# A change to a kernel

A Trainium2 kernel in raw Bass. Each change is traced through the code before it is run; then its result is given, and at the end why.

## The inputs

From the reference program:

~~~python
kernel_name = 'mk_decoder_preln_d4_seqx_r4_ed7d3e'
~~~

The reference program's inputs, by name, type and shape:

~~~text
x: float32 [16, 128, 256]
ctx_1024: float32 [16, 128, 256]
mask_BxS2_bf1: bool [16, 128]
L0_attn_Wq: float32 [768, 256]
L0_attn_bq: float32 [768]
L0_attn_gq: float32 [16]
L0_attn_bq_ln: float32 [16]
L0_attn_keys: float32 [32, 64, 16]
L0_attn_values: float32 [32, 64, 32]
L0_attn_Wres: float32 [32, 16]
L0_attn_bres: float32 [32]
L0_attn_Wmem: float32 [64, 32]
L0_attn_bmem: float32 [64]
L0_attn_Wo: float32 [256, 1024]
L0_attn_g_out: float32 [256]
L0_attn_b_out: float32 [256]
L0_xattn_Wk: float32 [256, 256]
L0_xattn_Wv: float32 [256, 256]
L0_xattn_bv: float32 [256]
L0_xattn_Wq: float32 [256, 256]
L0_xattn_bq: float32 [256]
L0_xattn_Wo: float32 [256, 256]
L0_xattn_bo: float32 [256]
L0_ffn_router_weight: float32 [32, 256]
L0_ffn_router_bias: float32 [32]
L0_ffn_gate_w: float32 [32, 128, 256]
L0_ffn_up_w: float32 [32, 128, 256]
L0_ffn_down_w: float32 [32, 256, 128]
L0_ffn_shared_gate_w: float32 [256, 256]
L0_ffn_shared_up_w: float32 [256, 256]
L0_ffn_shared_down_w: float32 [256, 256]
L1_attn_W_in: float32 [256, 1024]
L1_attn_conv_w: float32 [512, 1, 4]
L1_attn_conv_b: float32 [512]
L1_attn_W_xproj: float32 [512, 33]
L1_attn_W_dt: float32 [1, 512]
L1_attn_b_dt: float32 [512]
L1_attn_A_log: float32 [512, 16]
L1_attn_D: float32 [512]
L1_attn_W_out: float32 [512, 256]
L1_attn_norm_w: float32 [256]
L1_xattn_gm: float32 [256]
L1_xattn_bm: float32 [256]
L1_xattn_gl: float32 [256]
L1_xattn_bl: float32 [256]
L1_xattn_Wq: float32 [256, 1024]
L1_xattn_Wk: float32 [256, 1024]
L1_xattn_Wv: float32 [256, 1024]
L1_xattn_Wo: float32 [1024, 256]
L1_ffn_kernel: bfloat16 [256, 256]
L1_ffn_input_scale: float32 [1]
L1_ffn_kernel_scale: float32 [1]
L1_ffn_bias: bfloat16 [256]
L2_attn_Wq: float32 [256, 256]
L2_attn_Wk: float32 [256, 256]
L2_attn_Wv: float32 [256, 256]
L2_xattn_Wq: float32 [256, 256]
L2_xattn_bq: float32 [256]
L2_xattn_Wk: float32 [256, 256]
L2_xattn_bk: float32 [256]
L2_xattn_Wv: float32 [256, 256]
L2_xattn_bv: float32 [256]
L2_xattn_Wo: float32 [256, 256]
L2_xattn_bo: float32 [256]
L2_ffn_gate_W: float32 [256, 8]
L2_ffn_gate_b: float32 [8]
L2_ffn_W1: float32 [8, 256, 1024]
L2_ffn_b1: float32 [8, 1024]
L2_ffn_W2: float32 [8, 1024, 256]
L2_ffn_b2: float32 [8, 256]
L3_attn_w_in: float32 [256, 256]
L3_attn_b_in: float32 [256]
L3_attn_conv_w: float32 [256, 256, 3]
L3_attn_conv_b: float32 [256]
L3_attn_A_log: float32 [256, 16]
L3_attn_D: float32 [256]
L3_attn_w_B: float32 [16, 256]
L3_attn_b_B: float32 [16]
L3_attn_w_C: float32 [16, 256]
L3_attn_b_C: float32 [16]
L3_attn_w_d1: float32 [16, 256]
L3_attn_b_d1: float32 [16]
L3_attn_w_d2: float32 [256, 16]
L3_attn_b_d2: float32 [256]
L3_attn_w_out: float32 [256, 256]
L3_attn_b_out: float32 [256]
L3_xattn_Wq: float32 [256, 256]
L3_xattn_bq: float32 [256]
L3_xattn_Wkv: float32 [256, 512]
L3_xattn_bkv: float32 [512]
L3_xattn_Wproj: float32 [256, 256]
L3_xattn_bproj: float32 [256]
L3_ffn_wi: float32 [1024, 256]
L3_ffn_bi: float32 [1024]
L3_ffn_wo: float32 [256, 1024]
L3_ffn_bo: float32 [256]
L3_ffn_lora_A: float32 [8, 16, 256]
L3_ffn_lora_B: float32 [8, 1024, 16]
L3_ffn_gate_w: float32 [8, 256]
L3_ffn_gate_b: float32 [8]
~~~

## The kernel

This version passes the check below. Parts that the changes do not touch are left out, as marked.

~~~python
from contextlib import ExitStack
import numpy as np
import concourse.bass as bass
from concourse import mybir
F32 = mybir.dt.float32
BF16 = mybir.dt.bfloat16
FP8 = mybir.dt.float8e4
U32 = mybir.dt.uint32
U8 = mybir.dt.uint8
ALU = mybir.AluOpType
ACT = mybir.ActivationFunctionType
AX = mybir.AxisListType
P = 128
D = 256
KC = D // P
NSEQ = 16
GROUP = 4
NGROUP = NSEQ // GROUP
GT = GROUP * P
BANK = 512
# ... lines 21 to 25 left out
        self.totals, self.sem, self.num, self.per, self.base = totals, sem, num, per, totals.get(num, 0)
    def up(self, by=1):
        self.totals[self.num] = self.totals.get(self.num, 0) + by
        return self.sem, by
    def at(self, turn, part=None):
        return self.sem, self.base + turn * self.per + (self.per if part is None else part + 1)
class Fills:
    def __init__(self, s, name, banks, by):
        self.banks, self.by = banks, by
        self.full = s.flag(name + "_full")
        self.gone = {e: s.flag(f"{name}_emptied_{e}") for e in sorted(set(by))}
    def bank(self, n):
        return self.banks[n % len(self.banks)]
    def filled(self, n):
        return self.full.at(n)
    def done(self, n):
        return self.gone[self.by[n % len(self.by)]].up()
    def emptied(self, n):
        e = self.by[n % len(self.by)]
        rounds, left = divmod(n, len(self.by))
        return self.gone[e].at(rounds * self.by.count(e) + self.by[:left + 1].count(e) - 1)
    def before(self, n):
        return [self.emptied(n - len(self.banks))] if n >= len(self.banks) else []
class Planned(Fills):
    def __init__(self, s, name, banks, plan):
        super().__init__(s, name, banks, [e for _, e in plan])
        self.number = {what: n for n, (what, _) in enumerate(plan)}
    def __getitem__(self, what):
        return self.number[what]
# ... lines 55 to 57 left out
        self.twins = [ctx.enter_context(nc.psum_tensor(f"bank{n}", [P, 2, BANK], F32)) for n in range(4)]
        self.banks = [twin[:, n, :] for twin in self.twins for n in range(2)]
# ... lines 60 to 71 left out
        at = self.low
# ... lines 73 to 81 left out
    def __init__(self, c, name, wanted, side, early=()):
        self.c, self.name, self.side, self.early = c, name, side, early
# ... lines 84 to 89 left out
        at = self.c.low if self.side == "low" else self.c.high - self.size
# ... lines 91 to 125 left out
        self.at, self.end = c.low + low, c.high - high
        self.sems = []
    def sb(self, name, shape, dt=F32):
        at = self.at
        self.at += size_of(shape, dt)
        assert self.at <= self.end, (self.name, name, self.at, self.end)
        return self.c.nc.alloc_sbuf_tensor_at(f"{self.name}_{name}", shape, dt, offset=at)
    def flag(self, name, per=1):
# ... lines 134 to 156 left out
    def stats(self, n, x):
        dve, mv = self.c.nc.vector, self.mv[n % self.sets]
        if n >= self.sets:
            dve.wait_ge(*self.normed.at(n - self.sets))
        for b in range(self.rows):
            t = dve.bn_stats(self.bn[:, b, :], x(b))
        t.then_inc(*self.sums.up())
        dve.wait_ge(*self.sums.at(n))
        for b in range(self.rows):
            t = dve.bn_aggr(mv[:, b, :], self.bn[:, b, :])
        t.then_inc(*self.moments.up())
    def root(self, n):
        pool, mv, rs = self.c.nc.gpsimd, self.mv[n % self.sets], self.rs[n % self.sets]
        pool.wait_ge(*self.moments.at(n))
        pool.tensor_tensor(rs[:, :], mv[:, :, 1], self.c.eps[:, 0:1].broadcast_to([P, self.rows]), ALU.add).then_inc(*self.shifted.up())
        pool.wait_ge(*self.shifted.at(n))
        pool.tensor_tensor(rs[:, :], rs[:, :], self.c.mhalf[:, 0:1].broadcast_to([P, self.rows]), ALU.pow).then_inc(*self.inverse.up())
    def apply(self, n, x, out):
        dve, mv, rs = self.c.nc.vector, self.mv[n % self.sets], self.rs[n % self.sets]
        dve.wait_ge(*self.inverse.at(n))
        for b in range(self.rows):
            dve.tensor_scalar(out(b), x(b), mv[:, b, 0:1], rs[:, b:b + 1], ALU.subtract, ALU.mult).then_inc(*self.normed.up())
# ... lines 179 to 181 left out
def taking_turns(main, ahead, every=1):
    for n, step in enumerate(main):
# ... lines 184 to 197 left out
    norm = Norm(c, s, "norm")
    xh, xT = s.sb("xh", [P, GROUP, D]), s.sb("xT", [P, KC, GT])
    cT = s.sb("cT", [P, KC, GT]) if cross else xT
    qT, kT = [s.sb(f"qT{n}", [P, KC, GT]) for n in range(2)], [s.sb(f"kT{n}", [P, KC, GT]) for n in range(2)]
    v = [s.sb(f"v{n}", [P, GROUP, D]) for n in range(2)]
    prob, pT, oT = s.sb("prob", [P, GROUP, P]), s.sb("pT", [P, GROUP, P]), s.sb("oT", [P, KC, GT])
    nmax, total, inv = s.sb("nmax", [P, GROUP]), s.sb("total", [P, GROUP]), s.sb("inv", [P, GROUP])
    if cross:
        bqs, bvs, shift = s.sb("bqs", [P, KC]), s.sb("bvs", [P, KC, P]), s.sb("shift", [P, D])
    front = Fills(s, "front", c.banks[0:4], "av")
# ... lines 208 to 212 left out
    flat = lambda t: t[:, :, :].rearrange("p b k -> p (b k)")
    row = lambda n: X[:, n, :]
# ... lines 215 to 239 left out
        elif what in ("qk0", "qk1"):
# ... lines 241 to 325 left out
        elif what in ("qk0", "qk1"):
# ... lines 327 to 375 left out
        elif what in ("qk0", "qk1"):
# ... lines 377 to 453 left out
    norm = Norm(c, s, "norm")
    xh, xT, cT = s.sb("xh", [P, GROUP, D]), s.sb("xT", [P, KC, GT]), s.sb("cT", [P, KC, GT])
# ... lines 456 to 460 left out
    pT = [[s.sb(f"pT{n}{j}", [P, 4, P]) for j in range(4)] for n in range(2)]
    top, inv, oT = s.sb("top", [P, 4, 4]), s.sb("inv", [P, KC, P]), [s.sb(f"oT{n}", [P, KC, P]) for n in range(2)]
# ... lines 463 to 466 left out
    row = lambda n: X[:, n, :]
# ... lines 468 to 474 left out
        ahead = []
# ... lines 476 to 494 left out
    side = Planned(s, "side", c.banks[7:8], [(step, emptier[step[0]][step[1] % len(emptier[step[0]])]) for step in order() if step[0] in emptier])
    score = [Fills(s, f"score{j}", [c.banks[j]], "a") for j in range(4)]
    flip = Fills(s, "flip", c.banks[4:6], "av")
    mix = Fills(s, "mix", c.banks[6:7], "v")
# ... lines 499 to 516 left out
        elif what in ("q", "k"):
# ... lines 518 to 592 left out
        at = side["turn", n]
# ... lines 594 to 599 left out
        at = side["value", n]
        engine.wait_ge(*side.filled(at))
        made = side.bank(at)[:, :].rearrange("p (b h r e) -> p b h r e", b=2, r=2, e=hd)
        to = v[g % 2][:, 2 * half:2 * half + 2, :, :].rearrange("p b (h r) e -> p b h r e", r=2)
# ... lines 604 to 704 left out
def perceiver(c, s, w, name, heads=16, hd=64):
    nc, X = c.nc, c.X
    pe, act, dve, pool = nc.tensor, nc.scalar, nc.vector, nc.gpsimd
    HB, UNITS = 8, 4 * NSEQ
# ... lines 709 to 714 left out
    qT, kT = [s.sb(f"qT{n}", [P, HB, P]) for n in range(2)], [s.sb(f"kT{n}", [P, HB, 2 * P]) for n in range(2)]
    v = [s.sb(f"v{n}", [P, 2, heads * hd]) for n in range(2)]
    masked, prob = [s.sb(f"masked{n}", [P, 4, 2 * P]) for n in range(2)], [s.sb(f"prob{n}", [P, 4, 2 * P]) for n in range(3)]
    low, total, inv = s.sb("low", [P, 2, 4]), s.sb("total", [P, 3, 4]), s.sb("inv", [P, 3, 4])
    pT = [s.sb(f"pT{n}", [P, 2, 2, P]) for n in range(4)]
    oT = [s.sb(f"oT{n}", [P, HB, P]) for n in range(2)]
# ... lines 721 to 724 left out
    row = lambda n: X[:, n, :]
# ... lines 726 to 734 left out
        ahead = []
# ... lines 736 to 762 left out
    side = Planned(s, "side", c.banks[7:8], [(step, emptier[step[0]][step[1] % len(emptier[step[0]])]) for step in order() if step[0] in emptier])
    score = [Fills(s, f"score{j}", c.banks[2 * j:2 * j + 2], "v") for j in range(2)]
# ... lines 765 to 865 left out
        at = side["k", n]
# ... lines 867 to 870 left out
        at = side["v", n]
# ... lines 872 to 1087 left out
def mamba_weights(name):
    NB = 4
# ... lines 1090 to 1093 left out
def mamba(c, s, w, name, taps=4):
    nc, X = c.nc, c.X
    pe, act, dve, pool = nc.tensor, nc.scalar, nc.vector, nc.gpsimd
    NB, PAD, LONG = 4, taps - 1 + P, 1e30
    norm = Norm(c, s, "norm")
    eps = s.sb("eps", [P, 1])
    power, grow, back = s.sb("power", [P, GROUP]), s.sb("grow", [P, GROUP]), s.sb("back", [P, GROUP])
    xn, xT, xi = s.sb("xn", [P, GROUP, D]), s.sb("xT", [P, KC, GT]), s.sb("xi", [P, NB, GROUP, PAD])
# ... lines 1102 to 1111 left out
    row = lambda n: X[:, n, :]
    halves = lambda t, half: t[:, 2 * half:2 * half + 2, :]
    by_sequence = lambda t: t.rearrange("p (b t) -> p b t", b=GROUP)
    def order():
# ... lines 1116 to 1122 left out
        ahead, behind = [], []
        for g in range(NGROUP):
            ahead = front(g + 1) if g + 1 < NGROUP else []
            for half in range(2):
                yield from scan.steps(2 * g + half, ahead, behind)
                behind = [("finish", 2 * g + half)] + ([("out", 2 * g), ("out", 2 * g + 1)] if half else [])
# ... lines 1129 to 1131 left out
    side = Planned(s, "side", c.banks[6:8], [(step, emptier[step[0]]) for step in order() if step[0] in emptier])
# ... lines 1133 to 1145 left out
        elif what in ("inner", "gate"):
# ... lines 1147 to 1156 left out
        elif what in ("project", "delta"):
# ... lines 1158 to 1166 left out
        elif what in ("spread", "sum"):
# ... lines 1168 to 1179 left out
    def scalar(what, n):
# ... lines 1181 to 1210 left out
        elif what == "silu":
            act.wait_ge(*convolved.at(4 * n + 3))
            act.wait_ge(*side.emptied(side["gate", 4 * n + 3]))
            flat = lambda t: t[:, :, :].rearrange("p m t -> p (m t)")
# ... lines 1215 to 1217 left out
        elif what == "delta":
            at = side[what, n]
            act.wait_ge(*side.filled(at))
            for half in range(2):
                if n >= 2 and half == 0:
                    act.wait_ge(*scan.scanned.at(16 * (2 * (n - 2) + 1) + 15))
                for m in range(2 * half, 2 * half + 2):
                    scale, bias = w["w_dt"][:, m:m + 1], w["cols"][:, m, taps + 1:taps + 2]
# ... lines 1226 to 1228 left out
        elif what == "step":
            g, half = divmod(n, 2)
            flat = halves(soft, half).rearrange("p m t -> p (m t)")
# ... lines 1232 to 1285 left out
        elif what in ("spread", "scan"):
# ... lines 1287 to 1339 left out
def sequence_ssm(c, s, w, name, taps=3, rank=16):
    nc, X = c.nc, c.X
    pe, act, dve, pool = nc.tensor, nc.scalar, nc.vector, nc.gpsimd
    PAD, LONG = P + taps - 1, 1e30
    norm, last = Norm(c, s, "norm"), Norm(c, s, "last")
    square, whole = s.sb("square", [P, GROUP]), s.sb("whole", [P, GROUP])
    grow, back = s.sb("grow", [P, GROUP]), s.sb("back", [P, GROUP])
    xn, xT, h0 = s.sb("xn", [P, GROUP, D]), s.sb("xT", [P, KC, GT]), s.sb("h0", [P, KC, GROUP, PAD])
# ... lines 1348 to 1360 left out
    row = lambda n: X[:, n, :]
    by_sequence = lambda t: t.rearrange("p (b t) -> p b t", b=GROUP)
    flat = lambda t: t[:, :, :].rearrange("p m t -> p (m t)")
    def order():
# ... lines 1365 to 1370 left out
        behind = []
        for g in range(NGROUP):
            ahead = front(g + 1) if g + 1 < NGROUP else []
            yield from scan.steps(g, ahead, behind)
            yield from behind
            behind = [("finish", g), ("back", 2 * g), ("back", 2 * g + 1), ("last", g), ("out", 2 * g), ("out", 2 * g + 1)]
# ... lines 1377 to 1379 left out
    side = Planned(s, "side", c.banks[6:8], [(step, emptier[step[0]]) for step in order() if step[0] in emptier])
    def tensor(what, n):
        if what in emptier:
# ... lines 1383 to 1415 left out
        elif what in ("project", "rank"):
# ... lines 1417 to 1425 left out
        elif what in ("spread", "sum"):
# ... lines 1427 to 1561 left out
        elif what in ("spread", "scan"):
# ... lines 1563 to 1642 left out
def lora(c, s, w, name, experts=8, ff=1024, rank=16):
    nc, X = c.nc, c.X
    pe, act, dve, pool = nc.tensor, nc.scalar, nc.vector, nc.gpsimd
    FC = ff // P
    norm = Norm(c, s, "norm")
    xh, xT = s.sb("xh", [P, GROUP, D]), [s.sb(f"xT{n}", [P, KC, GT]) for n in range(2)]
# ... lines 1649 to 1656 left out
    row = lambda n: X[:, n, :]
    wide = [P, GROUP, experts]
    def order():
# ... lines 1660 to 1664 left out
        for g in range(NGROUP):
            ahead = front(g + 1) if g + 1 < NGROUP else []
# ... lines 1667 to 1681 left out
    side = Planned(s, "side", c.banks[4:6], [(step, emptier[step[0]][step[1] % len(emptier[step[0]])]) for step in order() if step[0] in emptier])
# ... lines 1683 to 1685 left out
        if what in emptier:
# ... lines 1687 to 1697 left out
        elif what in ("gate", "down"):
# ... lines 1699 to 1735 left out
        at = side["turn", n]
# ... lines 1737 to 1858 left out
def fp8_linear(c, s, w, name):
# ... lines 1860 to 1862 left out
    norm = Norm(c, s, "norm")
# ... lines 1864 to 1870 left out
    xT, yb = [s.sb(f"xT{n}", [P, KC, GT], BF16) for n in range(2)], [s.sb(f"yb{n}", [P, GROUP, D], BF16) for n in range(2)]
    begun, cast, sized, widened, spilled, doubled, chosen, quantized = (s.flag(k) for k in ("begun", "cast", "sized", "widened", "spilled", "doubled", "chosen", "quantized"))
    biased, scaled, added = s.flag("biased"), s.flag("scaled", GROUP), s.flag("added")
    turn, out = Fills(s, "turn", c.banks[0:4], "a"), Fills(s, "out", c.banks[4:8], "a")
    row = lambda n: X[:, n, :]
# ... lines 1876 to 1919 left out
    def scalar(what, n):
        if what == "begin":
            act.wait_ge(*begun.at(1))
        elif what == "quantize":
            size, scale, value = quantized_from(n)
# ... lines 1925 to 1928 left out
            act.activation(pick[:, 0:size], value, ACT.Abs, scale=scale).then_inc(*sized.up())
# ... lines 1930 to 1935 left out
        elif what == "turn":
            for k in range(KC):
# ... lines 1938 to 1940 left out
                act.copy(xT[n % 2][:, k, :], turn.bank(KC * n + k)[:, 0:GT // 2].bitcast(BF16)).then_inc(*turn.done(KC * n + k))
        elif what == "out":
# ... lines 1943 to 1946 left out
            act.activation(yb[g % 2][:, b, :], out.bank(n)[:, 0:D], ACT.Copy, scale=prod[:, 0:1]).then_inc(*out.done(n))
    def vector(what, n):
        if what == "begin":
            dve.wait_ge(*w.ready)
            dve.tensor_copy(identb[:, :], c.ident[:, :]).then_inc(*begun.up())
# ... lines 1952 to 1961 left out
        elif what == "quantize":
            size, scale, value = quantized_from(n)
# ... lines 1964 to 1969 left out
            dve.tensor_scalar(small8[n % 2][:, 0:size], value, scale, None, ALU.mult, saturate=False).then_inc(*cast.up())
            dve.tensor_scalar(big8[:, 0:size], value, scale, 0.5, ALU.mult, ALU.mult, saturate=False).then_inc(*spilled.up())
# ... lines 1972 to 1994 left out
class Lists:
    def __init__(self, c, s, w, side, hot, one, experts, picks, tiles):
        self.c, self.w, self.side, self.hot, self.one = c, w, side, hot, one
        self.experts, self.picks, self.tiles = experts, picks, tiles
        E, cols = experts, NSEQ * picks
        self.held, self.full = s.sb("held", [P, NSEQ + 1, E]), s.sb("full", [P, E, NSEQ])
        self.counts, self.first, self.row0 = s.sb("counts", [P, E]), s.sb("first", [P, E + 1]), s.sb("row0", [P, E])
        self.slot, self.at, self.pos, self.tile = s.sb("slot", [P, NSEQ, E]), s.sb("at", [P, cols]), s.sb("pos", [P, cols]), s.sb("tile", [P, cols])
        self.marks, self.lane, self.token = s.sb("marks", [P, tiles]), s.sb("lane", [P, 1]), s.sb("token", [P, NSEQ])
        self.spot, self.mine = [s.sb(f"spot{n}", [P, P]) for n in range(4)], [s.sb(f"mine{n}", [P, picks, tiles]) for n in range(4)]
# ... lines 2005 to 2017 left out
    def begin(self, begun):
# ... lines 2019 to 2022 left out
        dve.tensor_tensor(self.spot[0][:, :], w["iota"][:, :], self.c.ident[:, :], ALU.mult).then_inc(*self.marked.up())
# ... lines 2024 to 2027 left out
    def hold(self, g, ready):
        pool = self.c.nc.gpsimd
        pool.wait_ge(*ready)
        for b in range(GROUP * g, GROUP * g + GROUP):
            if b:
                pool.wait_ge(*self.held_up.at(0, b - 1))
            pool.tensor_tensor(self.held[:, b + 1, :], self.held[:, b, :], self.hot[:, b, :], ALU.add).then_inc(*self.held_up.up())
    def tensor(self, what, n):
        pe, side, w, E = self.c.nc.tensor, self.side, self.w, self.experts
        if what == "rank":
            cols, rank, total = NSEQ * E, side["rank", 0], side["total", 0]
# ... lines 2039 to 2041 left out
            pe.matmul(side.bank(total)[:, 0:E], self.c.ones[:, :], self.held[:, NSEQ, :], start=True, stop=True).then_inc(*side.full.up())
            pe.matmul(side.bank(rank)[:, 0:cols], w["earlier"][:, :], self.hot[:, :, :].rearrange("p b e -> p (b e)"), start=True, stop=False)
            pe.matmul(side.bank(rank)[:, 0:cols], self.c.ones[:, :], self.held[:, 0:NSEQ, :].rearrange("p b e -> p (b e)"), start=False, stop=True).then_inc(*side.full.up())
        elif what == "owner":
# ... lines 2046 to 2049 left out
            pe.matmul(side.bank(at)[0:1, 0:self.tiles], self.owner[0:self.tiles, :], self.c.ident[0:self.tiles, 0:self.tiles], start=True, stop=True).then_inc(*side.full.up())
# ... lines 2051 to 2062 left out
    def vector(self, what, n):
        dve, side, w, E, picks = self.c.nc.vector, self.side, self.w, self.experts, self.picks
        if what == "slots":
            rank, total = side["rank", 0], side["total", 0]
            dve.wait_ge(*side.filled(total))
            dve.tensor_tensor(self.full[:, :, :], side.bank(total)[:, 0:E].unsqueeze(2).broadcast_to([P, E, NSEQ]),
                              self.marks[:, 0:NSEQ].unsqueeze(1).broadcast_to([P, E, NSEQ]), ALU.is_gt).then_inc(*side.done(total))
            dve.wait_ge(*side.emptied(total))
            dve.tensor_reduce(self.counts[:, :], self.full[:, :, :], AX.X, ALU.add).then_inc(*self.counted.up())
            dve.wait_ge(*self.counted.at(0, 0))
            dve.tensor_tensor_scan(self.first[:, 1:E + 1], self.c.ones[:, 0:E], self.counts[:, :], 0.0, ALU.mult, ALU.add).then_inc(*self.counted.up())
# ... lines 2074 to 2123 left out
class MemoryRows:
# ... lines 2125 to 2134 left out
    def loaded(self, n):
        return (self.first if n == 0 else self.few if n < 4 else self.rest).at(0)
# ... lines 2137 to 2142 left out
            sp.dma_start(self.c.X[8 * a:8 * a + 8, :, :], self.turned[:, 8 * a:8 * a + 8, :].rearrange("b n d -> n b d")).then_inc(*self.back.up(16))
        if n == NSEQ - 1:
            sp.wait_ge(*self.back.at(n))
def memory_attention(c, s, w, name, slots=48, kdim=16, nkeys=64, hd=64, chunks=6, per=8, pairs=4):
    nc, held = c.nc, c.rows
    X = held.tile
    pe, act, dve, pool = nc.tensor, nc.scalar, nc.vector, nc.gpsimd
    UNITS, RING = chunks * NSEQ, 6
    norm, last = Norm(c, s, "norm", rows=1), Norm(c, s, "last", rows=1)
    kn, kbd, vw = s.sb("kn", [P, 16]), s.sb("kbd", [P, pairs, pairs * P]), s.sb("vw", [P, 16, P])
    wr, brow = s.sb("wr", [P, per, hd]), s.sb("brow", [P, 2, hd])
    mean, bmean, eights, least = s.sb("mean", [P, KC, slots]), s.sb("bmean", [P, slots]), s.sb("eights", [P, hd]), s.sb("least", [P, 1])
    xh, xT = [s.sb(f"xh{n}", [P, D]) for n in range(3)], s.sb("xT", [P, KC, P])
    q, sq, qv = s.sb("q", [P, slots, kdim]), s.sb("sq", [P, slots, kdim]), s.sb("qv", [P, slots])
    qT = [s.sb(f"qT{n}", [P, chunks, P]) for n in range(2)]
    t = [s.sb(f"t{n}", [P, 2, per, nkeys]) for n in range(RING)]
    top, low = [s.sb(f"top{n}", [P, per, 8]) for n in range(2)], [s.sb(f"low{n}", [P, per, 8]) for n in range(2)]
    tot, base = [s.sb(f"tot{n}", [P, per]) for n in range(2)], [s.sb(f"base{n}", [P, per]) for n in range(2)]
    pT, neg = [s.sb(f"pT{n}", [P, pairs, P]) for n in range(2)], [s.sb(f"neg{n}", [P, BANK]) for n in range(2)]
    fk, fq = [s.sb(f"fk{n}", [P, 8, P]) for n in range(2)], [s.sb(f"fq{n}", [P, 8, P]) for n in range(2)]
    fv, sm = [s.sb(f"fv{n}", [P, 2 * per, hd]) for n in range(2)], [[s.sb(f"sm{j}{n}", [P, 4, P]) for n in range(2)] for j in range(2)]
    den, oT, y = [s.sb(f"den{n}", [P, BANK]) for n in range(2)], s.sb("oT", [P, 8, P]), [s.sb(f"y{n}", [P, D]) for n in range(2)]
    wr1 = sm[1][1][:, 0, 0:hd]
# ... lines 2166 to 2168 left out
    negated, kept, inverted = (s.flag(k) for k in ("negated", "kept", "inverted"))
    centred, stored = s.flag("centred"), s.flag("stored", 3)
    row = lambda n: X[:, n, :]
    flat = lambda a: a.rearrange("p s k -> p (s k)")
    feature = lambda n: (n // chunks) * 4 + (0, 1, None, None, 2, 3)[n % chunks]
# ... lines 2174 to 2194 stand in the diff
                if (n + 1) % chunks == 0:
                    yield from ahead
                    ahead = []
                yield "score", n + 1
            if n == 0:
# ... lines 2200 to 2233 stand in the diff
                     "pair": [(("pair", 2 * n + j), "v") for j in range(2)], "mix": [(("num", n), "v"), (("den", n), "a")], "out": [(("out", n), "v")]}.get(what, [])
    side = Planned(s, "side", c.banks[6:8], attended)
    def tensor(what, n):
        if (what, n) in front.number:
# ... lines 2238 to 2240 left out
        if (what, n) in side.number and what != "pair":
# ... lines 2242 to 2246 left out
        elif what == "keys":
            pe.wait_ge(*keyed.at(0))
            for j in range(pairs):
                m = pe.transpose(side.bank(to)[:, j * P:(j + 1) * P], w["keys"][:, n * pairs + j, :], c.ident[:, :])
            m.then_inc(*side.full.up())
        elif what == "vals":
            for j in range(pairs):
                m = pe.matmul(side.bank(to)[:, j * P:(j + 1) * P], w["vals"][:, n * pairs + j, :], w["wmem2"][:, :], start=True, stop=True)
            m.then_inc(*side.full.up())
        elif what in ("res", "bres"):
            pe.wait_ge(*w.ready)
            pe.matmul(side.bank(to)[:, 0:hd], w["wres" if what == "res" else "bres"][:, :], w["wmem"][:, :], start=True, stop=True).then_inc(*side.full.up())
        elif what == "xturn":
            pe.wait_ge(*norm.normed.at(n))
            for k in range(KC):
                m = pe.transpose(front.bank(at)[:, k * P:(k + 1) * P], xh[n % 3][:, k * P:(k + 1) * P], c.ident[:, :])
            m.then_inc(*front.full.up())
        elif what == "query":
            a, half = divmod(n, 2)
            lo, hi = (0, BANK) if half == 0 else (BANK, slots * kdim)
            if n == 0:
                pe.wait_ge(*begun.at(0, 5))
            pe.wait_ge(*front.emptied(front["xturn", a]))
            for k in range(KC):
                m = pe.matmul(front.bank(at)[:, 0:hi - lo], xT[:, k, :], w["wq"][:, k, lo:hi], start=k == 0, stop=k == KC - 1)
            m.then_inc(*front.full.up())
        elif what == "qturn":
            a, half = divmod(n, 2)
            pe.wait_ge(*scaled.at(a))
            for i, ch in enumerate(range(4) if half == 0 else (4, 5)):
                m = pe.transpose(front.bank(at)[:, i * P:(i + 1) * P], flat(q[:, :, :])[:, ch * P:(ch + 1) * P], c.ident[:, :])
            m.then_inc(*front.full.up())
        elif what == "score":
            a, ch = divmod(n, chunks)
            if n == 0:
                pe.wait_ge(*side.emptied(side["keys", 3]))
# ... lines 2283 to 2289 stand in the diff
            pe.wait_ge(*picked.at(n))
            for j in range(pairs):
                m = pe.transpose(turn.bank(n)[:, j * P:(j + 1) * P], flat(t[n % RING][:, 0, :, :])[:, j * P:(j + 1) * P], c.ident[:, :])
            m.then_inc(*turn.full.up())
        elif what == "recall":
            a, ch = divmod(n, chunks)
            if n == 0:
                pe.wait_ge(*side.emptied(side["vals", 3]))
# ... lines 2298 to 2311 stand in the diff
            pe.wait_ge(*kept.at(4 * a + 3))
            for j in range(2):
                for gone in side.before(side["pair", 2 * n + j]):
                    pe.wait_ge(*gone)
            for i in range(4):
                for j in range(2):
                    rows = slice(hd * j, hd * j + hd)
                    m = pe.matmul(side.bank(side["pair", 2 * n + j])[:, i * P:(i + 1) * P], fk[a % 2][rows, 4 * half + i, :], fq[a % 2][rows, 4 * half + i, :],
# ... lines 2320 to 2322 left out
        elif what == "mix":
            a, half = divmod(n, 2)
            pe.wait_ge(*recall.emptied(chunks * a + 3))
            if n == 0:
                pe.wait_ge(*begun.at(0, 6))
            for part in ("num", "den"):
# ... lines 2329 to 2331 left out
                for j in range(2):
                    pe.wait_ge(*side.emptied(side["pair", 2 * n + j]))
# ... lines 2334 to 2344 left out
    def scalar(what, n):
# ... lines 2346 to 2348 left out
            for i in range(2):
                act.activation(t[i][:, :, :, :].rearrange("p a s k -> p (a s k)"), w["keys"][:, 8 * i:8 * i + 8, :].rearrange("p v k -> p (v k)"), ACT.Square).then_inc(*keyed.up())
        elif what == "keys":
# ... lines 2352 to 2359 stand in the diff
            act.copy(xT[:, :, :].rearrange("p k t -> p (k t)"), front.bank(at)[:, 0:D]).then_inc(*front.done(at))
        elif what == "square":
            act.wait_ge(*front.emptied(front["query", 2 * n + 1]))
            act.activation(flat(sq[:, :, :]), flat(q[:, :, :]), ACT.Square).then_inc(*squared.up())
        elif what == "scale":
            act.wait_ge(*summed.at(n))
# ... lines 2366 to 2387 stand in the diff
            act.activation(both, both, ACT.Exp).then_inc(*exped.up())
# ... lines 2389 to 2422 stand in the diff
            elif n == 0:
                act.wait_ge(*begun.at(0, 6))
            act.wait_ge(*side.filled(to))
            act.activation(den[n % 2][:, :], side.bank(to)[:, :], ACT.Ln, bias=least[:, 0:1]).then_inc(*side.done(to))
            act.wait_ge(*side.emptied(to))
            act.activation(den[n % 2][:, :], den[n % 2][:, :], ACT.Exp, scale=-1.0).then_inc(*inverted.up())
    def vector(what, n):
# ... lines 2430 to 2447 left out
        elif what == "centre":
# ... lines 2449 to 2455 left out
            dve.memset(least[:, :], hd ** 0.5 * 1e-5).then_inc(*begun.up())
# ... lines 2457 to 2459 left out
        elif what == "res":
# ... lines 2461 to 2463 left out
            dve.tensor_copy(wr1, side.bank(to)[:, 0:hd]).then_inc(*side.done(to))
            dve.wait_ge(*side.emptied(to))
            dve.tensor_tensor(wr[:, :, :], wr1.unsqueeze(1).broadcast_to([P, per, hd]), w["own"][:, :].unsqueeze(2).broadcast_to([P, per, hd]), ALU.mult).then_inc(*centred.up())
        elif what == "bres":
# ... lines 2468 to 2470 left out
            for j in range(2):
                rows = slice(hd * j, hd * j + hd)
                m = dve.tensor_tensor(brow[rows, j, :], side.bank(to)[rows, 0:hd], w["bmem_row"][rows, :], ALU.add)
            m.then_inc(*side.done(to))
            dve.wait_ge(*side.emptied(to))
        elif what == "vals":
            to = side["vals", n]
            dve.wait_ge(*side.filled(to))
            if n == 3:
# ... lines 2480 to 2508 stand in the diff
            scores = t[n % RING][:, 0, :, :]
            if n >= 2:
                dve.wait_ge(*based.at(n - 2))
                dve.wait_ge(*spared.at(n - 2))
            dve.wait_ge(*score.emptied(n))
            for i in range(per):
# ... lines 2515 to 2519 left out
            dve.tensor_tensor(low[n % 2][:, :, :], top[n % 2][:, :, :], top[n % 2][:, :, 0:1].broadcast_to([P, per, 8]), ALU.subtract).then_inc(*lowered.up())
# ... lines 2521 to 2525 left out
        elif what == "spare":
            dve.wait_ge(*topped.at(n))
            for i in range(per):
                m = dve.match_replace(t[n % RING][:, 1, i, :], top[n % 2][:, i, :], t[n % RING][:, 0, i, :], -1e30)
            m.then_inc(*spared.up())
        elif what == "total":
            if n >= 2:
# ... lines 2533 to 2539 stand in the diff
                    dve.wait_ge(*side.filled(side["den", n - 2]))
# ... lines 2541 to 2570 stand in the diff
            both = t[n % RING][:, :, :, :]
            pool.tensor_tensor(both, both, base[n % 2][:, :].unsqueeze(1).unsqueeze(3).broadcast_to([P, 2, per, nkeys]), ALU.subtract).then_inc(*shifted.up())
        elif what == "exp":
# ... lines 2574 to 2587 stand in the diff
                pool.wait_ge(*w.ready)
            pool.wait_ge(*last.normed.at(n))
            pool.tensor_tensor(y[n % 2][:, :], y[n % 2][:, :], w["gbo"][:, 0, :], ALU.mult).then_inc(*stored.up())
            pool.wait_ge(*stored.at(n, 0))
            pool.tensor_tensor(y[n % 2][:, :], y[n % 2][:, :], w["gbo"][:, 1, :], ALU.add).then_inc(*stored.up())
            pool.wait_ge(*stored.at(n, 1))
            pool.tensor_tensor(row(n), row(n), y[n % 2][:, :], ALU.add).then_inc(*stored.up())
# ... lines 2595 to 2602 left out
def top1(c, s, w, name, experts=8, ff=1024, tiles=24):
    nc, X, W = c.nc, c.X, c.W
    pe, act, dve, pool, sp = nc.tensor, nc.scalar, nc.vector, nc.gpsimd, nc.sync
    FC, RING, E = ff // P, 8, experts
    rows = nc.dram_tensor(name + "_rows", (NSEQ, P, D), F32, kind="Internal").ap()
    made = nc.dram_tensor(name + "_made", (tiles, P, D), F32, kind="Internal").ap()
    norm = Norm(c, s, "norm")
    w2 = s.sb("w2", [P, E, FC, D])
    xh, gT = [s.sb(f"xh{n}", [P, GROUP, D]) for n in range(2)], s.sb("gT", [P, KC, GT])
# ... lines 2612 to 2614 left out
    xT, h = [gT[:, :, n * P:(n + 1) * P] for n in range(2)], [s.sb(f"h{n}", [P, FC, P]) for n in range(2)]
# ... lines 2616 to 2621 left out
    row = lambda n: X[:, n, :]
# ... lines 2623 to 2657 left out
        for what, n in order_of_fills:
# ... lines 2659 to 2664 left out
        order_of_fills += [("up", 2 * n - 2), ("up", 2 * n - 1)] if 1 <= n <= tiles else []
        order_of_fills += [("turn_h", 2 * n - 4), ("turn_h", 2 * n - 3)] if 2 <= n <= tiles + 1 else []
        order_of_fills += [("down", n - 3)] if 3 <= n else []
    side = Planned(s, "side", c.banks, list(fills()))
    lists = Lists(c, s, w, side, hot, one, E, 1, tiles)
    def tensor(what, n):
        if (what, n) in side.number and what not in ("rank", "owner", "list", "match", "up", "turn_h"):
# ... lines 2672 to 2701 left out
        elif what in ("rank", "owner", "list"):
            lists.tensor(what, n)
        elif what == "match":
# ... lines 2705 to 2708 left out
            pe.transpose(side.bank(at)[0:E, 0:tiles], mine8[0:tiles, :], c.ident[0:tiles, 0:tiles]).then_inc(*side.full.up())
# ... lines 2710 to 2770 left out
    def vector(what, n):
        at = side.number.get((what, n))
# ... lines 2773 to 2822 left out
        elif what in ("slots", "owner", "mine", "spot", "tokens"):
# ... lines 2824 to 2834 left out
        elif what == "turn_x":
# ... lines 2836 to 2838 left out
            dve.tensor_copy(xT[n % 2], side.bank(at)[:, 0:D].rearrange("p (k t) -> p k t", k=KC)).then_inc(*side.done(at))
# ... lines 2840 to 2898 left out
def top4(c, s, w, name, experts=32, groups=4, picks=4, tiles=96):
    nc, X = c.nc, c.X
    pe, act, dve, pool, sp = nc.tensor, nc.scalar, nc.vector, nc.gpsimd, nc.sync
    E, RING, PAIRS, per = experts, 8, tiles // 2, experts // groups
    rows = nc.dram_tensor(name + "_rows", (NSEQ, P, D), F32, kind="Internal").ap()
    made = nc.dram_tensor(name + "_made", (tiles, P, D), F32, kind="Internal").ap()
    norm = Norm(c, s, "norm")
    xh, gT = [s.sb(f"xh{n}", [P, GROUP, D]) for n in range(2)], [s.sb(f"gT{n}", [P, KC, GT]) for n in range(2)]
# ... lines 2907 to 2913 left out
    xT, h = [s.sb(f"xT{n}", [P, 2, KC, P]) for n in range(2)], [s.sb(f"h{n}", [P, 2, P]) for n in range(2)]
# ... lines 2915 to 2919 left out
    row = lambda n: X[:, n, :]
# ... lines 2921 to 2958 left out
    plan = []
# ... lines 2960 to 2970 left out
    side = Planned(s, "side", c.banks, plan)
    lists = Lists(c, s, w, side, hot, one, E, picks, tiles)
    def tensor(what, n):
        if (what, n) in side.number and what not in ("rank", "owner", "list", "shared_up"):
# ... lines 2975 to 3081 left out
    def choose(g):
        lane, mine = w["iota"][:, 0:groups].unsqueeze(1).broadcast_to(wide), slice(GROUP * g, GROUP * g + GROUP)
# ... lines 3084 to 3235 left out
def program(nc, W, out, blocks):
    with ExitStack() as ctx:
        c = Core(nc, ctx, W)
        c.X = c.tile("X", [P, NSEQ, D])
        c.ident, c.ones, c.causal = c.tile("ident", [P, P]), c.tile("ones", [P, P]), c.tile("causal", [P, P])
        c.mhalf, c.eps, c.minus = c.tile("mhalf", [P, 1]), c.tile("eps", [P, 1]), c.tile("minus", [P, 1])
# ... lines 3242 to 3412 left out
~~~

## The check

Each version is built for the chip and then run in the instruction-level simulator with its race detector on. The run must end, and the outputs must be finite and agree with the reference within bounds. A version can fail by a data race, a semaphore race, a deadlock, NaN or inf, wrong values, a read of memory that it has not written, or a refusal by the build. The simulator fills memory that was never written with NaN and refuses most reads of bytes that still belong to an earlier tile. The race detector takes semaphore waits and drains, with what follows from them, as order. Queue order serves between TensorE's matmuls and transposes, except in the row-tile case below; on another engine it does not order a compute instruction's write after an earlier compute instruction's read, whatever the distance. It also counts as data races, when nothing orders them, two engines on one PSUM bank and 32-partition quadrant, reads included; two matmuls from different row tiles of one tiling mode into one bank and quadrant; and two Pool instructions in which different Q7 cores both read or both write the same 16 partitions, the cores being counted from each operand's start partition. A wait on an engine's compute instruction covers its earlier compute instructions. Most reads of SBUF or PSUM bytes last written under another tensor's name are refused, padding included.

## Change 1, to the kernel above

~~~diff
--- before.py
+++ after.py
@@ -2174,21 +2174,24 @@
     value = lambda n: n % chunks in (2, 3)
     def order():
         def front(a):
-            return [("norm", a), ("stats", a + 1), ("xturn", a), ("query", 2 * a), ("query", 2 * a + 1), ("square", a), ("scale", a), ("qturn", 2 * a), ("qturn", 2 * a + 1)]
+            return [("norm", a), ("xturn", a), ("xcopy", a), ("query", 2 * a), ("qadd", 2 * a), ("query", 2 * a + 1), ("qadd", 2 * a + 1), ("square", a), ("qsum", a),
+                    ("scale", a), ("qmul", a), ("qturn", 2 * a), ("qcopy", 2 * a), ("qturn", 2 * a + 1), ("qcopy", 2 * a + 1)]
+        def attend(a):
+            return [("pair", 2 * a), ("sm", 2 * a), ("pair", 2 * a + 1), ("sm", 2 * a + 1), ("mix", 2 * a), ("den", 2 * a), ("oT", 2 * a), ("mix", 2 * a + 1), ("den", 2 * a + 1),
+                    ("oT", 2 * a + 1), ("out", a), ("y", a), ("ynorm", a), ("store", a)]
         begins = [("res", 0), ("bres", 0)] + [("vals", j) for j in range(4)]
-        def attend(a):
-            return [("pair", 2 * a), ("pair", 2 * a + 1), ("mix", 2 * a), ("mix", 2 * a + 1), ("out", a), ("ystats", a), ("ynorm", a), ("store", a)]
         yield "begin", 0
         yield "stats", 0
         yield "centre", 0
         for step in front(0):
             yield step
-            if step == ("query", 1):
+            if step == ("query", 0):
                 for j in range(4):
                     yield "keys", j
         ahead, behind = [], []
         yield "score", 0
-        for n in range(UNITS + 4):
+        yield "scopy", 0
+        for n in range(UNITS + 5):
             if n % chunks == 0 and n // chunks + 1 < NSEQ:
                 ahead = front(n // chunks + 1)
             if n + 1 < UNITS:
@@ -2200,34 +2203,47 @@
                 yield from begins
             if 0 <= n - 2 < UNITS:
                 yield "exp", n - 2
+            if 0 <= n - 1 < UNITS:
+                yield "log", n - 1
+            if 0 <= n - 5 < UNITS:
+                yield "rcopy", n - 5
+                if (n - 5) % chunks == chunks - 1:
+                    yield from behind
+                    behind = attend((n - 5) // chunks)
             if n < UNITS:
                 yield "top", n
             if behind:
                 yield behind.pop(0)
+            if ahead:
+                yield ahead.pop(0)
             if 0 <= n - 1 < UNITS:
                 yield "base", n - 1
             if 0 <= n - 3 < UNITS:
                 yield "turn", n - 3
+            if n + 1 < UNITS:
+                yield "scopy", n + 1
+            if behind:
+                yield behind.pop(0)
             if ahead:
                 yield ahead.pop(0)
             if n < UNITS:
                 yield "spare", n
+            if 0 <= n - 3 < UNITS:
+                yield "tcopy", n - 3
             if behind:
                 yield behind.pop(0)
+            if ahead:
+                yield ahead.pop(0)
             if 0 <= n - 4 < UNITS:
                 yield "recall", n - 4
-                if (n - 4) % chunks == chunks - 1:
-                    yield from behind
-                    behind = attend((n - 4) // chunks)
-            if ahead:
-                yield ahead.pop(0)
             if n < UNITS:
                 yield "total", n
         yield from behind
     def plan(of):
         return [((what, n), of[what][n % len(of[what])]) for what, n in order() if what in of]
-    front = Planned(s, "front", c.banks[5:6], plan({"xturn": "a", "query": "v", "qturn": "a"}))
-    score, turn, recall = Fills(s, "score", c.banks[0:2], "a"), Fills(s, "turn", c.banks[2:3], "a"), Fills(s, "recall", c.banks[3:5], "a")
+    front = Planned(s, "front", c.banks[3:4], plan({"xturn": "a", "query": "v", "qturn": "a"}))
+    by_bank = lambda a: a.rearrange("p (j x) -> p j x", j=2)
+    score, turn, recall = Fills(s, "score", [c.twins[0][:, :, 0:2 * P]], "a"), Fills(s, "turn", c.banks[2:3], "a"), Fills(s, "recall", [c.twins[2][:, :, 0:2 * P]], "a")
     attended = []
     for what, n in order():
         attended += {"keys": [(("keys", n), "a")], "vals": [(("vals", n), "v")], "res": [(("res", n), "v")], "bres": [(("bres", n), "v")],
@@ -2283,7 +2299,10 @@
             for gone in score.before(n):
                 pe.wait_ge(*gone)
             pe.wait_ge(*front.emptied(front["qturn", 2 * a + ch // 4]))
-            pe.matmul(score.bank(n)[:, :], qT[a % 2][:, ch, :], kbd[:, ch % pairs, :], start=True, stop=True).then_inc(*score.full.up())
+            for j in range(2):
+                strip = slice(hd * j, hd * j + hd)
+                m = pe.matmul(score.bank(n)[:, j, :], qT[a % 2][strip, ch, :], kbd[strip, ch % pairs, j * 2 * P:(j + 1) * 2 * P], start=True, stop=True)
+            m.then_inc(*score.full.up())
         elif what == "turn":
             for gone in turn.before(n):
                 pe.wait_ge(*gone)
@@ -2298,14 +2317,20 @@
             for gone in recall.before(n):
                 pe.wait_ge(*gone)
             pe.wait_ge(*turn.emptied(n))
-            for j in range(pairs):
-                out, res, known = recall.bank(n)[:, j * P:(j + 1) * P], wr[:, 2 * j:2 * j + 2, :].rearrange("p s d -> p (s d)"), vw[:, ch % pairs * pairs + j, :]
-                if value(n):
-                    pe.matmul(out, qT[a % 2][:, ch, :], res, start=True, stop=False)
-                    m = pe.matmul(out, pT[n % 2][:, j, :], known, start=False, stop=True)
-                else:
-                    pe.matmul(out, res, qT[a % 2][:, ch, :], start=True, stop=False)
-                    m = pe.matmul(out, known, pT[n % 2][:, j, :], start=False, stop=True)
+            for i in range(2):
+                for j in (i, i + 2):
+                    strip = slice(j // 2 * hd, j // 2 * hd + hd)
+                    out, res, mine = recall.bank(n)[:, j // 2, i * P:(i + 1) * P], wr[strip, 2 * j:2 * j + 2, :].rearrange("p s d -> p (s d)"), qT[a % 2][strip, ch, :]
+                    if value(n):
+                        pe.matmul(out, mine, res, start=True, stop=False)
+                    else:
+                        pe.matmul(out, res, mine, start=True, stop=False)
+                for j in (i, i + 2):
+                    out, known = recall.bank(n)[:, j // 2, i * P:(i + 1) * P], vw[:, ch % pairs * pairs + j, :]
+                    if value(n):
+                        m = pe.matmul(out, pT[n % 2][:, j, :], known, start=False, stop=True)
+                    else:
+                        m = pe.matmul(out, known, pT[n % 2][:, j, :], start=False, stop=True)
             m.then_inc(*recall.full.up())
         elif what == "pair":
             a, half = divmod(n, 2)
@@ -2352,8 +2377,8 @@
             to = side["keys", n]
             act.wait_ge(*side.filled(to))
             act.copy(kbd[:, n, :], side.bank(to)[:, :]).then_inc(*side.done(to))
-        elif what == "xturn":
-            at = front[what, n]
+        elif what == "xcopy":
+            at = front["xturn", n]
             if n:
                 act.wait_ge(*front.filled(front["query", 2 * n - 1]))
             act.wait_ge(*front.filled(at))
@@ -2366,22 +2391,22 @@
             act.activation(qv[:, :], qv[:, :], ACT.Ln).then_inc(*rooted.up())
             act.wait_ge(*rooted.at(n, 0))
             act.activation(qv[:, :], qv[:, :], ACT.Exp, scale=-0.5).then_inc(*rooted.up())
-        elif what == "qturn":
+        elif what == "qcopy":
             a, half = divmod(n, 2)
-            at = front[what, n]
+            at = front["qturn", n]
             lo, hi = (0, 4) if half == 0 else (4, 6)
             if a >= 2:
                 act.wait_ge(*recall.filled(chunks * (a - 2) + hi - 1))
             act.wait_ge(*front.filled(at))
             act.activation(qT[a % 2][:, lo:hi, :].rearrange("p c t -> p (c t)"), front.bank(at)[:, 0:(hi - lo) * P], ACT.Identity, bias=w["gb"][:, 1:2],
                            scale=w["gb"][:, 0:1]).then_inc(*front.done(at))
-        elif what == "score":
+        elif what == "scopy":
             if n >= RING:
                 act.wait_ge(*turn.filled(n - RING))
             elif n < 2:
                 act.wait_ge(*keyed.at(0))
             act.wait_ge(*score.filled(n))
-            act.copy(flat(t[n % RING][:, 0, :, :]), score.bank(n)[:, :]).then_inc(*score.done(n))
+            act.copy(by_bank(flat(t[n % RING][:, 0, :, :])), score.bank(n)[:, :, :]).then_inc(*score.done(n))
         elif what == "exp":
             both = t[n % RING][:, :, :, :].rearrange("p a s k -> p (a s k)")
             act.wait_ge(*shifted.at(n))
@@ -2389,34 +2414,34 @@
         elif what == "top":
             act.wait_ge(*lowered.at(n))
             act.activation(flat(low[n % 2][:, :, :]), flat(low[n % 2][:, :, :]), ACT.Exp).then_inc(*raised.up())
-        elif what == "total":
+        elif what == "log":
             act.wait_ge(*totalled.at(n))
             act.activation(tot[n % 2][:, :], tot[n % 2][:, :], ACT.Ln).then_inc(*logged.up())
-        elif what == "turn":
+        elif what == "tcopy":
             if n >= 2:
                 act.wait_ge(*recall.filled(n - 2))
             act.wait_ge(*turn.filled(n))
             act.copy(pT[n % 2][:, :, :].rearrange("p j t -> p (j t)"), turn.bank(n)[:, :]).then_inc(*turn.done(n))
-        elif what == "recall":
+        elif what == "rcopy":
             a, ch = divmod(n, chunks)
             if value(n):
                 if ch == 2 and a >= 2:
                     act.wait_ge(*side.filled(side["num", 2 * (a - 2) + 1]))
                 act.wait_ge(*recall.filled(n))
-                act.copy(flat(fv[a % 2][:, per * (ch - 2):per * (ch - 1), :]), recall.bank(n)[:, :]).then_inc(*recall.done(n))
+                act.copy(by_bank(flat(fv[a % 2][:, per * (ch - 2):per * (ch - 1), :])), recall.bank(n)[:, :, :]).then_inc(*recall.done(n))
             else:
                 f = feature(n)
                 to = (fk if ch < 2 else fq)[a % 2][:, ch % 4 * pairs:ch % 4 * pairs + pairs, :].rearrange("p j t -> p (j t)")
                 if f >= 2:
                     act.wait_ge(*kept.at(f - 2))
                 act.wait_ge(*recall.filled(n))
-                act.activation(neg[f % 2][:, :], recall.bank(n)[:, :], ACT.Relu, scale=-1.0).then_inc(*negated.up())
+                act.activation(by_bank(neg[f % 2][:, :]), recall.bank(n)[:, :, :], ACT.Relu, scale=-1.0).then_inc(*negated.up())
                 if ch == 0 and a >= 2:
                     act.wait_ge(*side.filled(side["pair", 4 * (a - 2) + 3]))
-                act.activation(to, recall.bank(n)[:, :], ACT.Relu).then_inc(*recall.done(n))
+                act.activation(by_bank(to), recall.bank(n)[:, :, :], ACT.Relu).then_inc(*recall.done(n))
                 act.wait_ge(*negated.at(f))
                 act.activation(neg[f % 2][:, :], neg[f % 2][:, :], ACT.Exp, scale=-1.0).then_inc(*positive.up())
-        elif what == "mix":
+        elif what == "den":
             to = side["den", n]
             if n >= 2:
                 act.wait_ge(*side.emptied(side["num", n - 2]))
@@ -2480,29 +2505,32 @@
                 dve.wait_ge(*centred.at(2))
             dve.tensor_tensor(vw[:, pairs * n:pairs * n + pairs, :], side.bank(to)[:, :].rearrange("p (j d) -> p j d", j=pairs),
                               brow[:, :, :].rearrange("p j d -> p (j d)").unsqueeze(1).broadcast_to([P, pairs, P]), ALU.add).then_inc(*side.done(to))
-        elif what == "stats" and n < NSEQ:
+        elif what == "stats":
             dve.wait_ge(*held.loaded(n))
             norm.stats(n, lambda b: row(n))
         elif what == "norm":
             if n >= 3:
                 dve.wait_ge(*side.emptied(side["out", n - 3]))
             norm.apply(n, lambda b: row(n), lambda b: xh[n % 3][:, :])
-        elif what == "query":
+            if n + 1 < NSEQ:
+                dve.wait_ge(*held.loaded(n + 1))
+                norm.stats(n + 1, lambda b: row(n + 1))
+        elif what == "qadd":
             a, half = divmod(n, 2)
-            at = front[what, n]
+            at = front["query", n]
             lo, hi = (0, 32) if half == 0 else (32, slots)
             if n and half == 0:
                 dve.wait_ge(*front.filled(front["qturn", 2 * a - 1]))
             dve.wait_ge(*front.filled(at))
             dve.tensor_tensor(flat(q[:, lo:hi, :]), front.bank(at)[:, 0:(hi - lo) * kdim], w["bq"][:, lo * kdim:hi * kdim], ALU.add).then_inc(*front.done(at))
-        elif what == "square":
+        elif what == "qsum":
             if n:
                 dve.wait_ge(*scaled.at(n - 1))
             dve.wait_ge(*squared.at(n))
             dve.tensor_reduce(qv[:, :], sq[:, :, :], AX.X, ALU.add).then_inc(*summed.up())
             dve.wait_ge(*summed.at(n, 0))
             dve.tensor_scalar(qv[:, :], qv[:, :], 1.0 / kdim, 1e-5, ALU.mult, ALU.add).then_inc(*summed.up())
-        elif what == "scale":
+        elif what == "qmul":
             dve.wait_ge(*rooted.at(n))
             dve.tensor_tensor(q[:, :, :], q[:, :, :], qv[:, :].unsqueeze(2).broadcast_to([P, slots, kdim]), ALU.mult).then_inc(*scaled.up())
         elif what == "top":
@@ -2533,7 +2561,7 @@
                 dve.wait_ge(*based.at(n - 2))
             dve.wait_ge(*raised.at(n))
             dve.tensor_reduce(tot[n % 2][:, :], low[n % 2][:, :, :], AX.X, ALU.add).then_inc(*totalled.up())
-        elif what == "pair":
+        elif what == "sm":
             for j in range(2):
                 to = side["pair", 2 * n + j]
                 if n >= 2:
@@ -2541,30 +2569,33 @@
                 dve.wait_ge(*side.filled(to))
                 dve.tensor_tensor(sm[j][n % 2][:, :, :], side.bank(to)[:, :].rearrange("p (i t) -> p i t", i=4), w["causal"][:, :].unsqueeze(1).broadcast_to([P, 4, P]),
                                   ALU.mult).then_inc(*side.done(to))
-        elif what == "mix":
+        elif what == "oT":
             a, half = divmod(n, 2)
             num, to = side["num", n], side["den", n]
             if a and half == 0:
                 dve.wait_ge(*side.filled(side["out", a - 1]))
             dve.wait_ge(*inverted.at(n))
             dve.tensor_tensor(oT[:, 4 * half:4 * half + 4, :].rearrange("p i t -> p (i t)"), side.bank(num)[:, :], den[n % 2][:, :], ALU.mult).then_inc(*side.done(num))
-        elif what == "out":
+        elif what == "y":
             to = side["out", n]
             if n >= 2:
                 dve.wait_ge(*stored.at(n - 2))
             dve.wait_ge(*side.filled(to))
             dve.tensor_tensor(y[n % 2][:, :], side.bank(to)[:, 0:D], xh[n % 3][:, :], ALU.add).then_inc(*side.done(to))
-        elif what == "ystats":
             dve.wait_ge(*side.emptied(side["out", n]))
             last.stats(n, lambda b: y[n % 2][:, :])
         elif what == "ynorm":
             last.apply(n, lambda b: y[n % 2][:, :], lambda b: y[n % 2][:, :])
     def gpsimd(what, n):
         if what == "begin":
+            pool.tensor_tensor(y[0][:, 0:1], c.ones[:, 0:1], c.mhalf[:, 0:1], ALU.pow)
+        elif what == "centre":
             pool.wait_ge(*centred.at(0))
             pool.tensor_tensor(kn[:, :], kn[:, :], c.mhalf[:, 0:1].broadcast_to([P, 16]), ALU.pow).then_inc(*centred.up())
-        elif what == "stats" and n < NSEQ:
-            norm.root(n)
+        elif what == "stats":
+            norm.root(0)
+        elif what == "norm" and n + 1 < NSEQ:
+            norm.root(n + 1)
         elif what == "base":
             pool.wait_ge(*spared.at(n))
             pool.wait_ge(*based.at(n))
@@ -2574,14 +2605,14 @@
             pool.wait_ge(*exped.at(n))
             mine = flat(t[n % RING][:, 0, :, :])
             pool.tensor_tensor(mine, mine, flat(t[n % RING][:, 1, :, :]), ALU.subtract).then_inc(*picked.up())
-        elif what == "recall" and not value(n):
+        elif what == "rcopy" and not value(n):
             a, ch = divmod(n, chunks)
             f = feature(n)
             to = (fk if ch < 2 else fq)[a % 2][:, ch % 4 * pairs:ch % 4 * pairs + pairs, :].rearrange("p j t -> p (j t)")
             pool.wait_ge(*recall.emptied(n))
             pool.wait_ge(*positive.at(f))
             pool.tensor_tensor(to, to, neg[f % 2][:, :], ALU.add).then_inc(*kept.up())
-        elif what == "ystats":
+        elif what == "y":
             last.root(n)
         elif what == "store":
             if n == 0:
~~~

### Trace

1. The diff, hunk by hunk.
   - `order()`: producer and consumer steps are split (`xcopy`, `qadd`, `qsum`, `qmul`, `qcopy`, `scopy`, `tcopy`, `rcopy`, `log`, `sm`, `den`, `oT`, `y`). `front(a)` has 15 items and `attend(a)` 14. The loop runs to UNITS + 5. It pops three of `behind` and three of `ahead` per trip. `attend` is loaded after `rcopy n - 5` instead of `recall n - 4`.
   - Banks: front moves to bank 3. Score becomes one fill over twins[0] (banks 0, 1) and recall one fill over twins[2] (banks 4, 5).
   - PE `score` and `recall`: 64-row strips.
   - ACT: renamed steps, `by_bank` views of t, neg, fv, fk, fq.
   - DVE: `norm` now also runs stats n + 1; `y` now holds the add and `last.stats`.
   - Pool: a new pow into y[0], kn at `centre`, roots moved to `norm` and `y`.

2. Banks. twins[n] holds banks 2n and 2n+1. Score is 0-1, turn 2, front 3, recall 4-5, side 6-7. They are disjoint. An ACT read over two banks touches only banks that PE has filled behind `score.filled(n)` or `recall.filled(n)`, and PE refills after `emptied(n-1)`, because both lists now have length 1. Closed.

3. Score strips. j=0 contracts partitions 0-63 with kbd columns 0-255 into bank 0. j=1 contracts 64-127 with columns 256-511 into bank 1. A chunk holds 8 slots of 16 dims on partitions and 8×64 keys on columns, so a block-diagonal kbd has nothing in the omitted quarters. The row tiles write different banks. The Trainium skill's tensor-engine page says matmuls end in program order, so one increment on the last is enough.

4. Recall strips. wr is masked by `own`, so slots 2j, 2j+1 occupy partitions 32j to 32j+31. j=0,1 lie in 0-63 and j=2,3 in 64-127, as `j // 2 * hd` gives. Could a start=True clear an open group? For i=0 the groups are j=0 in bank 4 and j=2 in bank 5. Both receive their start=False matmul before i=1 opens j=1 and j=3. The PSUM page's bank-wide clearing of written bits therefore meets only finished groups. Each bank receives one 64-row tile position plus full-height matmuls, so two row tiles of one mode never share a bank. The columns match: j*128 = (j//2)*256 + (j%2)*128.

5. The unit pipeline, trip n. `score n+1` waits for `scopy n`, issued in trip n-1. `top n` waits for `score.emptied(n)`, the same copy. `log n-1` waits for total n-1, in trip n-1. `turn n-3` needs exp n-3 (trip n-1) and `tcopy n-4` (trip n-1). `tcopy n-3` waits for recall n-5, in trip n-1. `recall n-4` waits for `rcopy n-5`, earlier in trip n. `scopy n+1` waits for turn n-5, in trip n-2. At the last trip, n=100, rcopy 95 runs and attend(15) is then drained. No cycle here.

6. Front items. Three `ahead` pops per trip use up 15 items in trips 6m to 6m+4, before `score 6m+6` at trip 6m+5. `qcopy` for a≥2 waits for recalls 6(a-2)+3 and 6(a-2)+5, issued well before it. `norm n` then runs stats n+1, and Pool's root(n+1) is at the same step. Stats 0 and root(0) come from `stats 0`. Closed.

7. The xh ring of three. DVE at `norm n` has `dve.wait_ge(*side.emptied(side["out", n - 3]))` for n≥3. The matching increment is `side.done(to)` in DVE's `y` step of n-3, which reads `xh[n % 3]`. Both are on DVE, so `y n-3` must come before `norm n` in `order()`. Does it? Attention to block 0 is loaded when (n-5) % 6 == 5, so at n=10, after rcopy 5.
   - n=10: pair 0, sm 0, pair 1.
   - n=11: sm 1, mix 0, den 0. The flush at (n+1) % chunks == 0 concerns only `ahead`, which is already empty.
   - n=12: `ahead = front(3)`. First `behind` pop: oT 0. First `ahead` pop: `norm 3`. Later pops: mix 1, den 1.
   - n=13: oT 1, out 0, y 0.
   So `norm 3` precedes `y 0` by a full trip.

8. Could the wait be met some other way? `emptied` maps the fill number to a count of the flag of its own emptier. `out` is emptied by "v", and the count includes every v fill up to out 0 (res, bres, vals, pair 0-3, num 0-1, out 0). When DVE reaches `norm 3` it has emptied pairs 0-3 and num 0. Num 1 (oT 1) and out 0 (y 0) are still behind it in its own stream. No other engine raises that flag. `rcopy 5` does not force `behind` out early: `yield from behind` runs next at n=16.

9. Does this model of the old order agree with its passing? The old loop loaded attend(0) at n=9, after both pops. Trip 10 issued pairs 0 and 1, trip 11 mixes 0 and 1, and trip 12 `out 0` and `ystats 0`. Only then, after recall, did it issue `norm 3`. The old order met the wait by one position. The new list is 14 items long and starts one trip later, so it loses that margin. The lines that dispatch `order()` to the engines are left out. The printed step functions and the old order fit plain issue in that order per engine.

10. Remaining places. Pool's pow at `begin` writes y[0][:, 0:1] before DVE's `y 0`. Pool's later root instructions, which DVE waits on through `inverse`, cover it. Whether earlier users of those bytes are finished depends on block setup lines left out. Pool's root(0) now precedes kn, and DVE's stats 0 precedes `centre`, so that order is consistent. Keys after query 0: PE's query 1 waits for qadd 0 on DVE, which waits only for query 0. Attend's steps den, oT and mix follow one another correctly on the printed lines.

11. Weighing. The strips, banks and unit pipeline close. The certain fault is DVE's `norm 3` at trip 12 waiting for its own later `y 0`. DVE stops there; PE then lacks normed(3), and ACT and Pool stop too. This holds on every schedule. The only competitor, the early Pool write, is merely possible. The forecast is a deadlock in the first blocks of memory attention.

Verdict before the run: it deadlocks (chance of passing: 3 in 100).

### Result

The version deadlocked.

~~~text
DeadlockException: Deadlock detected!
simulate(): machine quiescent with 16 timeline(s) still parked — deadlock:
  Core 0: DVE waits for an instruction of its own.
  Core 0: DVE is stuck at I-6356 (EventSemaphore, just before kernel.py:178): L0_attn_side_emptied_v (Sem149) is 11 and must be >= 13. DVE I-6393 (TensorTensor, kernel.py:2578) 
~~~

## Trying a fix

Steps 7 and 8 found this: `L0_attn_side_emptied_v` needs 13 (6 setup fills, 4 pairs, 2 nums, out 0) but is 11 at `norm 3`. I-6393 is DVE's own later instruction. Loading `ahead` at trip 14 puts `norm 3` after `y 0`, without a fourth `xh`.

~~~diff
--- before.py
+++ after.py
@@ -2193,5 +2193,5 @@
         yield "scopy", 0
         for n in range(UNITS + 5):
-            if n % chunks == 0 and n // chunks + 1 < NSEQ:
+            if n % chunks == 2 and n // chunks + 1 < NSEQ:
                 ahead = front(n // chunks + 1)
             if n + 1 < UNITS:
~~~

For every a >= 3, `y a-3` is at trip 6a-5 and `norm a` at trip 6a-4. Nine front items are popped by trip 6a-2; the flush issues the other six in order before `score 6a`. No tile or fill is added. The risk is a race or another wait that the stop hid, in left-out lines or in the new strips; the printed waits all point backwards, so a pass is likely. Chance of passing: 84 in 100.

The patched version passed the check.

The pass confirms that `norm 3` placed after `y 0` no longer stops DVE; the patched version was not run on a chip. The patch cures the fault with no wait or buffer added. It gives up part of the spread: each later front starts two trips later, and six of its 15 items come in one flush. Draining `behind` before `ahead` is loaded would be another place to mend; no run tested it.

## Why change 1 failed

An engine that waits for an increment standing later in its own queue never reaches it. A wait for the reuse of a ring slot, raised by the waiting engine itself, is therefore met only by the order in which the steps are issued. In the passing kernel `out 0`, which held the increment, came just ahead of `norm 3` in trip 12.

The Trainium skill's strict FIFO order for VectorE makes it the chip's rule too, so a chip would hang as well (not run).

The trace in hindsight. Steps 7 and 8 decided it, and the message confirms their count.

Step 9 is false in "Only then, after recall, did it issue `norm 3`". The old loop popped `ahead` right after `turn`, so trip 12 gave `out 0`, `norm 3`, then `ystats 0`. The increment was in `out 0`, so the old order still met the wait. Its "starts one trip later" misleads too: the new list is loaded one trip later, but before that trip's pops, so both lists give their first item in trip 10. The margin is lost because `y 0` is the twelfth item at three a trip, where `out 0` was the fifth at two a trip.

Step 9 also rested on the left-out dispatch of `order()` to the engines, which the results now bear out. Step 10 left open whether earlier users of the `y[0]` bytes had finished; the patched version keeps that Pool write, and it passed the check.

To carry over. When a software pipeline's step order is stretched or its steps are split, recheck each wait, such as a ring-reuse wait, whose increment comes from the same engine: the step that raises it must still be issued earlier. If it is not, the reusing step can move later, the raising step can move earlier, or the ring can grow by enough slots.
